# A change to a kernel

A Trainium2 kernel in raw Bass. Each change is traced through the code before it is run; then its result is given, and at the end why.

## The inputs

The reference program's inputs, by name, type and shape:

~~~text
x: float32 [4, 1024, 512]
ctx_1024: float32 [4, 2048, 512]
fside_BxSx1_0: float32 [4, 1024, 1]
L0_attn_wq_w: float32 [512, 512]
L0_attn_wq_b: float32 [512]
L0_attn_wk_w: float32 [512, 512]
L0_attn_wk_b: float32 [512]
L0_attn_wv_w: float32 [512, 512]
L0_attn_wv_b: float32 [512]
L0_attn_vq_w: float32 [512, 512]
L0_attn_vq_b: float32 [512]
L0_attn_vk_w: float32 [512, 512]
L0_attn_vk_b: float32 [512]
L0_attn_vv_w: float32 [512, 512]
L0_attn_vv_b: float32 [512]
L0_attn_wo_w: float32 [512, 512]
L0_attn_wo_b: float32 [512]
L0_xattn_weight: float32 [2048, 512, 2]
L0_xattn_bias: float32 [2048]
L0_ffn_ternary_weight: int32 [512, 512]
L0_ffn_bias: float32 [512]
L0_ffn_act_scale: float32 []
~~~

## The kernel

This version passes the check below. Parts that the changes do not touch are left out, as marked.

~~~python
from contextlib import ExitStack
import concourse.bass as bass
from concourse import mybir
from concourse.alu_op_type import AluOpType as ALU
ACT = mybir.ActivationFunctionType
AX_X = mybir.AxisListType.X
F32 = mybir.dt.float32
F32R = mybir.dt.float32r
BF16 = mybir.dt.bfloat16
I32 = mybir.dt.int32
P = 128
B, S, F = 4, 1024, 512
N = B * S
KC = F // P
HEADS, DH = 32, 16
HALF = S // 2
SCALE = 0.25
PARTS = 2
ROWS = 3 * DH
ROWS_SHIFT = ROWS + PARTS
LANE = 64
QT = S // P
VW = 2 * DH
SLOTS = 2 * HEADS
PAIRS = SLOTS // 2
EPS = 1e-5
ROUND = 1.5 * 2.0 ** 23
QB = 127.0
FINITE = 3.0e38
DMA = 16
def combine(nc, block, sem, mem, x, x_t, room, w_nat, v_t, b_cols, vb_cols, bv_cols, vvb_row, w_hi, w_lo, qk_bias, v_bias, comb_out, bias_out):
    BANKS = 6
    GROUPS = 3 * KC
    with ExitStack() as ctx:
        sb = lambda name, shape, dt: ctx.enter_context(nc.sbuf_tensor(name, shape, dt))
# ... lines 36 to 74 left out
            def term(s, mt, kc):
                return nc.tensor.matmul(bank[(s * KC + mt) % BANKS], wn[s][:, kc, mt * P:(mt + 1) * P],
                                        vt[s][:, kc, :], start=(kc == 0), stop=(kc == KC - 1))
            def group(s, mt):
                if s * KC + mt >= BANKS:
                    pe.wait_ge(comb_out, s * KC + mt - BANKS + 1)
                for kc in range(KC):
                    mm = term(s, mt, kc)
                mm.then_inc(comb, 1)
# ... lines 84 to 145 left out
def load_x_block(sp, x, x_t, i, first):
    sp.dma_start(x["raw"][i][:], x_t.rearrange("(c p) n -> p c n", p=P)[:, :, bass.ds(first, HALF)])\
        .then_inc(x["in"][i], DMA)
def split_x_block(nc, dve, x, i, n, landed):
    dve.wait_ge(x["in"][i], landed)
    nc.vector.tensor_copy(x["hi"][i][:], x["raw"][i][:]).then_inc(x["hi_made"], 1)
    dve.wait_ge(x["hi_made"], n + 1)
    nc.vector.tensor_tensor(x["lo"][i][:], x["raw"][i][:], x["hi"][i][:].bitcast(F32), ALU.subtract)\
        .then_inc(x["made"], 1)
def product3(nc, out, terms, first=True, last=True):
    n = 3 * len(terms)
    i = 0
    for lh, ll, rh, rl in terms:
        for left, right in ((lh, rh), (lh, rl), (ll, rh)):
            mm = nc.tensor.matmul(out, left, right, start=(first and i == 0), stop=(last and i == n - 1))
            i += 1
    return mm
LEAD = 3 * QT
PROJECTED = N // HALF * 3 * KC
OPS = 12 * DMA
MAXES = 2 * PARTS * DMA
def load_op(sp, qk_scr, ops, i, s):
    q, k = [qk_scr[m, :, bass.ds(s * DH, DH), :] for m in range(2)]
    k = k.rearrange("a r (b l n) -> a r b l n", b=2, l=2)
    for lane in range(2):
        r0 = LANE * lane
        for r, (q_part, k_part) in enumerate(((0, 0), (0, 1), (1, 0))):
            rows = slice(r0 + r * DH, r0 + (r + 1) * DH)
            sp.dma_start(ops["q"][i][rows, :, :].bitcast(F32), q[q_part].rearrange("r (b n) -> r b n", b=2))\
                .then_inc(ops["in"][i], DMA)
            sp.dma_start(ops["k"][i][rows, :, :].bitcast(F32), k[k_part, :, :, lane, :]).then_inc(ops["in"][i], DMA)
def store_max(sp, ops, i, b):
    for lane in range(2):
        for part in range(PARTS):
            r = LANE * lane + ROWS + part
            sp.dma_start(ops["q"][i][r:r + 1, b, :].bitcast(F32),
                         ops["max_parts"][i % 2][b][:, part, :].bitcast(F32)).then_inc(ops["max_in"][i][b], DMA)
def score_lane(nc, mem, ops, i, b, t, lane):
    r = slice(LANE * lane, LANE * lane + ROWS)
    return nc.tensor.matmul(mem["pair"][t % 2][:, lane * HALF:(lane + 1) * HALF],
                            ops["q"][i][r, b, t:S:QT], ops["k"][i][r, b, :], start=True, stop=True)
def max_of_unit(nc, dve, mem, ops, b, t, n):
    dve.wait_ge(ops["s1_full"], n + 1)
    nc.vector.tensor_reduce(ops["max"][b][:, t:t + 1], mem["pair"][t % 2][:], AX_X, ALU.max,
                            negate=True).then_inc(ops["maxed"], 1)
def split_max(nc, pool, ops, i, b, n, units, stored=None):
    pool.wait_ge(ops["maxed"], units)
    if stored is not None:
        pool.wait_ge(ops["max_in"][(i - 2) % 4][b], stored)
    pool.sem_inc(ops["waited"], 1)
    m, out = ops["max"][b], ops["max_parts"][i % 2][b]
    nc.gpsimd.tensor_copy(out[:, 0, :], m[:]).then_inc(ops["split_step"], 1)
    pool.wait_ge(ops["split_step"], n + 1)
    nc.gpsimd.tensor_tensor(out[:, 1, :], m[:], out[:, 0, :].bitcast(F32), ALU.subtract).then_inc(ops["split"], 1)
def copy_values(nc, pool, ops, v_sb, s, i):
    values_of = v_sb[:].rearrange("p a f -> p (a f)").rearrange("p (s t d) -> p s t d", s=SLOTS, t=2 * QT)
    pool.sem_inc(ops["waited"], 1)
    nc.gpsimd.tensor_copy(ops["v"][i][:, :, 0:DH], values_of[:, bass.ds(s, 1), :, :]
                          .rearrange("p s t d -> p (s t) d")).then_inc(ops["v_ready"], 1)
def project(nc, block, sem, mem, x, x_t, w_hi, w_lo, qk_bias, v_bias, qk_scr, v_sb, ops, comb_out, bias_out, proj, qk_lo, v_out):
    BLK = N // HALF
    GROUPS = 3 * KC
    UNITS_FROM = BLK - LEAD // GROUPS
    BANKS = 4
    with ExitStack() as ctx:
        sb = lambda name, shape, dt: ctx.enter_context(nc.sbuf_tensor(name, shape, dt))
# ... lines 212 to 268 left out
            def unit(n):
                i, b, t = n // 16, n // QT % 2, n % QT
                if t == 0 and b == 0:
                    pe.wait_ge(ops["in"][i], OPS)
                if n >= 2:
                    pe.wait_ge(ops["maxed"], n - 1)
                score_lane(nc, mem, ops, i, b, t, 0)
                score_lane(nc, mem, ops, i, b, t, 1).then_inc(ops["s1_full"], 1)
# ... lines 277 to 282 left out
        def _(act):
            act.sem_inc(qk_lo, 8)
            act.wait_ge(bias_out, 3)
            with act.Fori(0, BLK // 2) as it:
                for i in range(2):
                    for j in range(2 * KC):
                        act.wait_ge(proj, (it * 2 + i) * GROUPS + j + 1)
                        act.wait_ge(stored[j % 4], ((it * 2 + i) * 2 + j // 4) * (PARTS * DMA) + DMA)
                        nc.scalar.activation(parts[j % 4][:, 0, :], bank[j % BANKS], ACT.Identity,
                                             bias=qk_bias[:, j // KC, j % KC:j % KC + 1]).then_inc(qk_hi, 1)
# ... lines 293 to 325 left out
        def _(pool):
            for b in range(2):
                for i in range(4):
                    pool.sem_inc(ops["max_in"][i][b], DMA)
            pool.wait_ge(v_out, KC + BLK // 2 * KC)
            copy_values(nc, pool, ops, v_sb, 0, 0)
            for n in range(LEAD // QT - 1):
                split_max(nc, pool, ops, n // 2, n % 2, n, n * QT + QT)
def attend(nc, block, sem, mem, qk_scr, v_sb, us_scr, r_scr, on_scr, cw_scr, wo_t, conv_w, x_nat, wo_b, tern_t, norm, late, ops, proj, qk_lo, v_out):
    STEPS = QT
    TILES = 4
    RING = 3
    DEEP = 4
    WIDE_FROM = 2 * STEPS + 5
    with ExitStack() as ctx:
        sb = lambda name, shape, dt: ctx.enter_context(nc.sbuf_tensor(name, shape, dt))
# ... lines 342 to 371 left out
        LAST = SLOTS // 4 - 1
        def load_taps(sp, w):
            sp.dma_start(taps[:], conv_w[bass.ds(w, 1), :, :, :].rearrange("a p (t c) n -> p (a t) (c n)", t=2))\
                .then_inc(taps_in, DMA)
        def score_bank(k, n, j, last):
            wide = (k * STEPS + n - WIDE_FROM) * TILES + j
            if last and wide >= 0:
                return wide_bank[wide % (2 * RING)]
            return s2_bank[(k * (STEPS * TILES) + n * TILES + j) % RING]
# ... lines 381 to 463 left out
            def pv(s, k, n):
                pe.wait_ge(exp_done, s * (STEPS * TILES) + n * TILES + TILES + RING)
                for j in range(TILES):
                    kt = n // 2 + QT // 2 * ((n + j) % 2)
                    mm = nc.tensor.matmul(pv_bank[32 * j:32 * j + 32, :], vop[k % 2][:, j // 2 * QT + kt, :],
                                          probs[n % DEEP][:, j, :], start=(n == 0), stop=(n == STEPS - 1))
                mm.then_inc(pv_step, 1)
# ... lines 471 to 479 left out
                            ready = s * (STEPS * TILES) + n * TILES + j + (2 if cell < 2 else 1)
                            if side == 1 and not (last and ahead >= 4):
                                if unit == QT:
                                    pe.wait_ge(op_in[ahead % 4], (it + ahead // 4 + 1) * OPS)
                                pe.wait_ge(maxed, s * 16 + unit + LEAD - 1)
                                b, t = 1 - unit // QT, unit % QT
                                score_lane(nc, mem, ops, ahead % 4, b, t, (n + 1) % 2)
                                score_lane(nc, mem, ops, ahead % 4, b, t, n % 2).then_inc(s1_full, 1)
                            if n == 0 and j % 2 == 0:
                                pe.wait_ge(max_in[k][j // 2], (it + 1) * MAXES + DMA)
                            s2(k, n, j, last, ready)
                    if n == 1:
                        pe.wait_ge(v_ready, s + 1)
                        pe.wait_ge(pv_out, s + 1)
                    if n > 0:
                        pv(s, k, n - 1)
                    elif not (first and k == 0):
                        pv(s - 1, (k - 1) % 4, STEPS - 1)
            for k in range(4):
                slot(0, k, first=True)
            with pe.Fori(1, LAST) as it:
                for k in range(4):
                    slot(it, k)
            for k in range(4):
                slot(LAST, k, last=True)
            pv(LAST * 4 + 3, 3, STEPS - 1)
        @block.scalar
        def _(act):
            act.sem_inc(exp_done, RING)
            act.sem_inc(pv_step, DEEP)
            act.sem_inc(pv_out, 1)
            for i in range(2):
                act.sem_inc(u_stored[i], DMA)
            def evacuate(s, k, uses):
                act.wait_ge(pv_step, s * STEPS + STEPS + DEEP)
                act.wait_ge(u_stored[k % 2], uses * DMA + DMA)
                nc.scalar.copy(u[k % 2][:], pv_bank).then_inc(pv_out, 1)
            def slots(it, first=False, last=False):
                for k in range(4):
                    s = it * 4 + k
                    for n in range(STEPS):
                        act.wait_ge(pv_step, s * STEPS + n + 1)
                        for j in range(TILES):
                            act.wait_ge(s2_full, s * (STEPS * TILES) + n * TILES + j + 1)
                            nc.scalar.activation(probs[n % DEEP][:, j, :], score_bank(k, n, j, last), ACT.Exp,
                                                 scale=SCALE).then_inc(exp_done, 1)
                            if n == 1 and j == 0 and not (first and k == 0):
                                evacuate(s - 1, (k - 1) % 4, it * 2 + (k - 1) // 2)
            slots(0, first=True)
            with act.Fori(1, LAST) as it:
                slots(it)
            slots(LAST, last=True)
            evacuate(LAST * 4 + 3, 3, LAST * 2 + 1)
        @block.vector
        def _(dve):
            def slot(it, k, first=False, units=16):
                s = it * 4 + k
                for n in range(units):
                    if n % QT == 0:
                        dve.wait_ge(split, s * 2 + n // QT + 2)
                    if n == 2 and k % 2 == 1 and not (first and k == 1):
                        recips(dve, nc, norm, it * 2 + (k - 3) // 2)
                    max_of_unit(nc, dve, mem, ops, 1 - n // QT, n % QT, s * 16 + n + LEAD)
            for k in range(4):
                slot(0, k, first=True)
            with dve.Fori(1, LAST) as it:
                for k in range(4):
                    slot(it, k)
            slot(LAST, 0)
            slot(LAST, 1)
            slot(LAST, 2, units=QT)
            recips(dve, nc, norm, PAIRS - 2)
            dve.wait_ge(late["tern_in"], DMA)
            nc.vector.tensor_scalar(late["tern"][:], late["tern_raw"][:], -1.0, None, ALU.add)\
                .then_inc(late["tern_made"], 1)
            dve.wait_ge(late["wo_in"], DMA)
            dve.wait_ge(late["tern_made"], 1)
            nc.vector.tensor_copy(late["wo_hi"][:], late["wo_raw"][:]).then_inc(late["wo_hi_made"], 1)
            dve.wait_ge(late["wo_hi_made"], 1)
            nc.vector.tensor_tensor(late["wo_lo"][:], late["wo_raw"][:], late["wo_hi"][:].bitcast(F32), ALU.subtract)\
                .then_inc(late["wo_made"], 1)
        @block.gpsimd
        def _(pool):
            def tap_parts(w):
                pool.wait_ge(taps_in, w * DMA + DMA)
                pool.wait_ge(wide_out, w * DMA + DMA)
                pool.sem_inc(waited, 1)
                hi, lo = wide[:, 0:3:2, 0, :], wide[:, 0:3:2, 1, :]
                nc.gpsimd.tensor_copy(hi, taps[:]).then_inc(taps_hi, 1)
                pool.wait_ge(taps_hi, w + 1)
                nc.gpsimd.tensor_tensor(lo, taps[:], hi.bitcast(F32), ALU.subtract).then_inc(taps_lo, 1)
            def both_parts(w):
                hi, lo = wide[:, 1, 0, :], wide[:, 1, 1, :]
                nc.gpsimd.tensor_tensor(both[:], taps[:, 0, :], taps[:, 1, :], ALU.add).then_inc(both_made, 1)
                pool.wait_ge(both_made, w + 1)
                pool.sem_inc(waited, 1)
                nc.gpsimd.tensor_copy(hi, both[:]).then_inc(both_hi, 1)
                pool.wait_ge(both_hi, w + 1)
                pool.wait_ge(taps_lo, w + 1)
                nc.gpsimd.tensor_tensor(lo, both[:], hi.bitcast(F32), ALU.subtract).then_inc(wide_made, 1)
            pool.wait_ge(proj, PROJECTED)
            for i in range(2, 4):
                nc.gpsimd.memset(kop[i][:].bitcast(F32), 1.0).then_inc(ones, 1)
            split_max(nc, pool, ops, 1, 0, 2, LEAD)
            pool.sem_inc(wide_out, DMA)
            pool.sem_inc(norm["parts_stored"], DMA)
            pool.sem_inc(norm["lo_made"], 1)
            def slot(it, k, first=False, last=False):
                s = it * 4 + k
                if not (last and k == 3):
                    pool.wait_ge(pv_step, s * STEPS + DEEP)
                    copy_values(nc, pool, ops, v_sb, s + 1, (k + 1) % 2)
                    use = None if first and k < 1 else (it + (k - 1) // 4) * MAXES + MAXES + DMA
                    split_max(nc, pool, ops, (k + 1) % 4, 1, s * 2 + 3, s * 16 + LEAD + QT, use)
                if k % 2 == 1 and not (first and k == 1):
                    normalise(pool, nc, norm, it * 2 + (k - 3) // 2)
                if k == 0:
                    tap_parts(it)
                if k == 2:
                    both_parts(it)
                if not (last and k >= 2):
                    split_max(nc, pool, ops, (k + 2) % 4, 0, s * 2 + 4, s * 16 + LEAD + 16, it * MAXES + MAXES + DMA)
            for k in range(4):
                slot(0, k, first=True)
            with pool.Fori(1, LAST) as it:
                for k in range(4):
                    slot(it, k)
            for k in range(4):
                slot(LAST, k, last=True)
        return pv_out
def store_out(sp, norm, us_scr, s, i):
    sp.dma_start(us_scr[bass.ds(s, 1), :, :].rearrange("s p n -> p (s n)"), norm["u"][i][:])\
        .then_inc(norm["u_stored"][i], DMA)
def load_pair(sp, norm, us_scr, t):
    for i in range(2):
        sp.wait_ge(norm["u_stored"][i], (t + 1) * DMA + DMA)
    sp.sem_inc(norm["waited"], 1)
    rows = us_scr.rearrange("s (j r) n -> (s j) r n", r=VW)[bass.ds(t * 8, 8), :, :]
    sp.dma_start(norm["sums"][:], rows[:, DH:DH + 1, :].rearrange("a o (h m) -> a (o h) m", m=VW))\
        .then_inc(norm["sums_in"], DMA)
    sp.wait_ge(norm["lo_made"], t + 1)
    sp.sem_inc(norm["waited"], 1)
    sp.dma_start(norm["o"][:], rows[:, 0:DH, :]).then_inc(norm["o_in"], DMA)
def load_recips(sp, norm, r_scr, t):
    rows = r_scr[bass.ds(t * 8, 8), :]
    sp.wait_ge(norm["recips_made"], t + 1)
    sp.sem_inc(norm["waited"], 1)
    sp.dma_start(rows.rearrange("a (h m) -> (a h) m", m=VW), norm["sums"][:]).then_inc(norm["recips_out"], DMA)
    sp.wait_ge(norm["recips_out"], t * DMA + DMA)
    sp.sem_inc(norm["waited"], 1)
    sp.dma_start(norm["den"][:], rows.rearrange("a (o m) -> a o m", o=1).broadcast_to([8, DH, HALF]))\
        .then_inc(norm["o_in"], DMA)
PART_STORES = 4 * DMA
def store_parts(sp, norm, on_scr, two, half):
    sp.wait_ge(norm["lo_made"], two * 2 + half + 2)
    sp.sem_inc(norm["waited"], 1)
    for head in range(2):
        for bl in range(2):
            p0 = 64 * head + VW * bl
            row = (half * 2 + head) * VW
            sp.dma_start(on_scr[:, bass.ds(two, 1), bl, row:row + VW, :].rearrange("a o p n -> p (a o) n"),
                         norm["parts"][p0:p0 + VW, :, :].bitcast(F32)).then_inc(norm["parts_stored"], DMA)
def recips(dve, nc, norm, t):
    dve.wait_ge(norm["sums_in"], t * DMA + DMA)
    nc.vector.reciprocal(norm["sums"][:], norm["sums"][:]).then_inc(norm["recips_made"], 1)
def normalise(pool, nc, norm, t):
    pool.wait_ge(norm["o_in"], t * (2 * DMA) + 2 * DMA)
    nc.gpsimd.tensor_tensor(norm["o"][:], norm["o"][:], norm["den"][:], ALU.mult).then_inc(norm["o_made"], 1)
    pool.wait_ge(norm["o_made"], t + 1)
    pool.wait_ge(norm["parts_stored"], t * PART_STORES + DMA)
    pool.sem_inc(norm["waited"], 1)
    nc.gpsimd.tensor_copy(norm["parts"][:, 0, :], norm["o"][:]).then_inc(norm["hi_made"], 1)
    pool.wait_ge(norm["hi_made"], t + 1)
    nc.gpsimd.tensor_tensor(norm["parts"][:, 1, :], norm["o"][:], norm["parts"][:, 0, :].bitcast(F32), ALU.subtract)\
        .then_inc(norm["lo_made"], 1)
def load_o(sp, late, on_scr, p, n, half):
    b, bl = 2 * p + n % 2, n // 2
    cols = slice(half * (HALF // 2), (half + 1) * (HALF // 2))
    for part, dst in enumerate((late["o_hi"], late["o_lo"])):
        sp.dma_start(dst[:, n % 2 * KC:(n % 2 + 1) * KC, cols].bitcast(F32),
                     on_scr[part, b * KC:(b + 1) * KC, bl, :, cols].rearrange("c p n -> p c n"))\
            .then_inc(late["o_in"][n % 2][half], DMA)
class Steps:
    def __init__(self, engine, sem):
        self.engine, self.sem, self.base, self.n = engine, sem, 0, 0
    def done(self, instruction):
        instruction.then_inc(self.sem, 1)
        self.n += 1
        self.engine.wait_ge(self.sem, self.base + self.n)
def finish(nc, block, sem, attended, mem, us_scr, r_scr, on_scr, cw_scr, norm, late, x_nat, ctx_in, conv_b, z0, ffn_b, act_scale, out):
    TT = S // P
    HF = F // 2
    GATES = (0, 2, 3, 1)
    CONVS = 4 * KC
    TILES = 2 * TT
    RING = 4
    WO_BANKS = (4, 2, 3, 5, 0, 1)
    WO_TILES = ((0, 0), (0, 1), (1, 0), (1, 1), (0, 2), (1, 2), (0, 3), (1, 3)) + \
        tuple((bi, t) for bi in range(2) for t in range(KC, TT))
    ORDER = (tuple(range(TILES)), (0, 1, 2, 3, 4, 5, 8, 9, 6, 10, 11, 7, 12, 13, 14, 15))
    O_AT = ({}, {0: 11, 1: 12, 3: 13, 4: 14, 6: 15})
    R_AT = ({}, {0: 14, 1: 15})
    TURN_AT = ({}, {1: 12, 3: 13, 5: 14, 7: 15})
    FFN_AT = ({}, {0: 11, 3: 12, 4: 13, 6: 14, 8: 15})
    COPY_AT = ({}, {0: 13, 2: 14, 4: 15})
    O_SLOT = {s: s - 6 for s in range(6, CONVS - 3)}
    R_SLOT = {s: s - 4 for s in range(4, CONVS - 3)}
    LAST_BANKS = (7, 4, 5)
    GAP_O, GAP_R, GAP_LAST = {12: 7, 13: 8, 14: 10}, {12: (9, 10), 13: (11,), 15: (12,)}, {13: 9}
    X_AT = {2: 10, 3: 11, 4: 9, 6: 12, 7: 14, 8: 13, 10: 15}
    def wo_tile(pos):
        return WO_TILES[pos]
    def wino_of(p, i):
        return ORDER[p][i] if 0 <= i < TILES and ORDER[p][i] < 2 * KC else None
    def ffn_tile(q):
        return q % 2, q // 4 + (KC if q % 4 < 2 else 0)
    def ffn_of(bi, t):
        return 4 * (t % KC) + (0 if t >= KC else 2) + bi
    place = {}
    def takes(*key):
        place[key] = len(place)
    for p in range(2):
        for i, pos in enumerate(ORDER[p]):
            if i in O_AT[p]:
                takes("ffn", p - 1, O_AT[p][i])
            takes("wo", p, pos)
        for s in range(CONVS):
            if s in O_SLOT:
                takes("ffn", p, O_SLOT[s])
            for slots in (GAP_O, GAP_LAST):
                if s in slots:
                    takes("ffn", p, slots[s])
            if s % 4 >= 2:
                for bi in range(2):
                    takes("ch"[s % 4 - 2], p, s // 4, bi)
    for q in range(11, TILES):
        takes("ffn", 1, q)
    added = {(0, pos): pos for pos in range(TILES)}
    for q in tuple(range(9)) + tuple(X_AT.values()):
        added[(1, q)] = len(added)
    def x2_place(p, q):
        bi, t = ffn_tile(q)
        return place["c" if t >= KC else "h", p, t % KC, bi]
    with ExitStack() as ctx:
        sb = lambda name, shape, dt: ctx.enter_context(nc.sbuf_tensor(name, shape, dt))
        woh, wol, oh, ol, gin = late["wo_hi"], late["wo_lo"], late["o_hi"], late["o_lo"], late["gates"]
        yo = norm["u"]
        yq = [norm["o"], norm["den"]]
        x1 = sb("x1", [P, 2, TT, F + 1], F32)
        over = lambda v, part: nc.alloc_sbuf_tensor_at(f"x_wino{v}{part}", [P, KC, 2, HF], F32R,
                                                       offset=late["first_ops"] + (2 * v + part) * KC * 2 * HF * 4)
        wx = [[over(v, part) if 2 * v + part < 3 else sb(f"x_wino{v}{part}", [P, KC, 2, HF], F32R)
               for part in range(PARTS)] for v in range(3)]
        cw = [sb(f"conv_w{i}", [P, 3, PARTS, KC, P], F32R) for i in range(2)]
        wob, wt = late["wo_bias"], late["tern"]
        ffb = sb("ffn_bias", [P, F], F32)
        z0s = sb("z0s", [P, B, TT], F32)
        cb = sb("conv_bias", [P, CONVS], F32)
        y = [sb(f"y{i}", [P, F], F32) for i in range(RING)]
        xi = [sb(f"x_int{i}", [P, F], BF16) for i in range(2)]
        xit = [sb(f"x_int_t{i}", [P, KC, P], BF16) for i in range(2)]
        ones = sb("ones_sq", [P, P], BF16)
        ident = sb("ident", [P, P], BF16)
        sc = sb("scale", [P, 6], F32)
        stats = sb("stats", [P, RING, 6], F32)
        mv = sb("mean_var", [P, RING, 2], F32)
        veps = sb("var_eps", [P, RING], F32)
        nmean = sb("neg_mean", [P, RING], F32)
        rstd = sb("rstd", [P, RING], F32)
        nmr = sb("neg_mean_rstd", [P, RING], F32)
        power = sb("minus_half", [P, 1], F32)
        eps = sb("eps", [P, 1], F32)
        zero = sb("zero", [P, 1], F32)
        unround = sb("minus_round", [P, 1], F32)
        bank = mem["banks"]
        xw = late["x_first"]
        const_in = sem("const_in")
        z0_in = sem("z0_in")
        cw_in = [sem(f"conv_w_in{i}") for i in range(2)]
        x_in = [sem(f"x_in{i}") for i in range(TILES)]
        x_wob = sem("x_wob_made")
        wo_full = sem("wo_full")
        wo_out = sem("wo_out")
        pad_made = sem("pad_made")
        wx_first = sem("x_wino_first")
        wx_last = sem("x_wino_last")
        wx_hi = sem("x_wino_hi")
        wx_made = sem("x_wino_made")
        c_in = [sem(f"c_in{g}") for g in range(4)]
        conv_full = sem("conv_full")
        gate_in = sem("gate_in")
        gate_out = sem("gate_out")
        cell_made = sem("cell_made")
        tanh_made = sem("tanh_made")
        h_made = sem("h_made")
        y_round = sem("y_round")
        xi_made = sem("xi_made")
        x2b_made = sem("x2b_made")
        tp_full = sem("tp_full")
        tp_out = sem("tp_out")
        ffn_full = sem("ffn_full")
        ffn_out = sem("ffn_out")
        stored = [sem(f"out_stored{i}") for i in range(2)]
        var_made = sem("var_made")
        prep = sem("prep")
        pow_made = sem("pow_made")
        rstd_made = sem("rstd_made")
        normed = sem("normed")
        const_made = sem("const_made")
        link = sem("link")
        def tmp(bi, c, v):
            return gin[:, c % 2, v, bi * HF:(bi + 1) * HF]
        def ffn_bank(p, q):
            return bank[LAST_BANKS[(q - 11) % 3] if p == 1 and q > 11 else 7]
        def x_at(bi, t):
            return x1[:, bi, t, 1:F + 1]
        @block.sync
        def _(sp):
            def load_x(p, bi, t):
                sp.dma_start(x_at(bi, t), x_nat[2 * p + bi, t * P:(t + 1) * P, :]).then_inc(x_in[bi * TT + t], DMA)
            def next_x(q):
                sp.wait_ge(ffn_out, q + 1)
                load_x(1, *ffn_tile(q))
            def load_ctx(p, m, g):
                row = (GATES[g] * KC + m) * P
                sp.dma_start(gin[:, g, :, :], ctx_in[2 * p:2 * p + 2, row:row + P, :].rearrange("b p f -> p b f"))\
                    .then_inc(c_in[g], DMA)
            def load_w(n):
                sp.dma_start(cw[n % 2][:].rearrange("p v a c n -> p (v a c n)").bitcast(F32), cw_scr[n % CONVS])\
                    .then_inc(cw_in[n % 2], DMA)
            def store(p, q):
                bi, t = ffn_tile(q)
                sp.wait_ge(normed, place["ffn", p, q] + 1 + RING)
                sp.dma_start(out[2 * p + bi, t * P:(t + 1) * P, :], yo[q % 2][:]).then_inc(stored[q % 2], DMA)
            def next_o(p, n, half):
                sp.wait_ge(wo_full, p * TILES + (4 * n - 4 if n < 2 else ((2, 7), (4, 8))[n - 2][half]))
                load_o(sp, late, on_scr, p, n, half)
            def first_ctx(p):
                for g in range(2):
                    sp.wait_ge(wx_made, 2 * p * KC + (6, 8)[g])
                    load_ctx(p, 0, g)
            def next_ctx(p, s):
                m, g = s // 4, s % 4
                if m == KC - 1 or g < 2:
                    return
                if g == 2:
                    sp.wait_ge(cell_made, p * KC + m + 1)
                    load_ctx(p, m + 1, 2)
                    sp.wait_ge(tanh_made, p * KC + m + 1)
                    sp.wait_ge(var_made, place["c", p, m, 1] + 1)
                    load_ctx(p, m + 1, 0)
                else:
                    sp.wait_ge(h_made, p * KC + m + 1)
                    load_ctx(p, m + 1, 1)
                    sp.wait_ge(var_made, place["h", p, m, 1] + 1)
                    load_ctx(p, m + 1, 3)
            def convs(p):
                for s in range(CONVS):
                    if s + 2 < CONVS:
                        sp.wait_ge(conv_full, p * CONVS + s + 1)
                        load_w(p * CONVS + s + 2)
                    if s > 0:
                        next_ctx(p, s - 1)
                    if p == 0 and s == 1:
                        store_parts(sp, norm, on_scr, PAIRS // 2 - 1, 1)
                        sp.wait_ge(norm["parts_stored"], PAIRS * PART_STORES + DMA)
                        for half in range(2):
                            next_o(1, 0, half)
                    if p == 0 and s == 4:
                        for half in range(2):
                            next_o(1, 1, half)
                    if s >= 6:
                        store(p, s - 6)
                        if p == 0:
                            next_x(s - 6)
            sp.wait_ge(attended, SLOTS + 1)
            sp.wait_ge(late["cw_stored"], CONVS * DMA + DMA)
            for pos in range(4, 8):
                load_x(0, *wo_tile(pos))
            sp.dma_start(z0s[:], z0).then_inc(z0_in, DMA)
            for pos in range(8, 10):
                load_x(0, *wo_tile(pos))
            for n in range(2, 4):
                next_o(0, n, 0)
            for pos in range(10, TILES):
                load_x(0, *wo_tile(pos))
            load_pair(sp, norm, us_scr, PAIRS - 1)
            for n in range(2, 4):
                next_o(0, n, 1)
            for n in range(2):
                load_w(n)
            for dst, src in ((sc[:, 0:1], act_scale.broadcast_to([P, 1])), (cb[:], conv_b),
                             (ffb[:], ffn_b.broadcast_to([P, F]))):
                sp.dma_start(dst, src).then_inc(const_in, DMA)
            sp.wait_ge(wo_out, 4)
            for g in range(2, 4):
                load_ctx(0, 0, g)
            load_recips(sp, norm, r_scr, PAIRS - 1)
            first_ctx(0)
            convs(0)
            for n in range(CONVS, CONVS + 2):
                sp.wait_ge(conv_full, n - 1)
                load_w(n)
            next_x(10)
            store(0, 10)
            next_x(11)
            sp.wait_ge(var_made, place["h", 0, KC - 1, 1] + 1)
            for g in range(2, 4):
                load_ctx(1, 0, g)
            next_o(1, 2, 0)
# ... lines 890 to 908 left out
        def _(pool):
            G = nc.gpsimd
# ... lines 911 to 913 left out
            def inv_std(*key):
                n = place[key]
                r = n % RING
                pool.wait_ge(var_made, n + 1)
                G.tensor_tensor(veps[:, r:r + 1], mv[:, r, 1:2], eps[:], ALU.add).then_inc(prep, 1)
                pool.wait_ge(prep, n + 1)
                G.tensor_tensor(rstd[:, r:r + 1], veps[:, r:r + 1], power[:], ALU.pow).then_inc(pow_made, 1)
                pool.wait_ge(pow_made, n + 1)
                G.tensor_scalar(nmr[:, r:r + 1], mv[:, r, 0:1], rstd[:, r:r + 1], -1.0, ALU.mult, ALU.mult)\
                    .then_inc(rstd_made, 1)
            def add_wob(p, bi, t):
                pool.wait_ge(x_in[bi * TT + t], (p if (bi, t) in WO_TILES[:KC] else p + 1) * DMA)
                G.tensor_tensor(x_at(bi, t), x_at(bi, t), wob[:], ALU.add).then_inc(x_wob, 1)
            def add_wob_first(i):
                pool.wait_ge(late["x_in"], KC * DMA)
                pool.wait_ge(late["wo_bias_in"], DMA)
                G.tensor_tensor(xw[:, i, :], xw[:, i, :], wob[:], ALU.add).then_inc(x_wob, 1)
            def add_ffb(p, q):
                pool.wait_ge(xi_made, p * TILES + q + 1)
                bi, t = ffn_tile(q)
                G.tensor_tensor(x_at(bi, t), x_at(bi, t), ffb[:], ALU.add).then_inc(x2b_made, 1)
            def pad(p):
                G.tensor_copy(x1[:, :, :, 0:1], z0s[:, 2 * p:2 * p + 2, :].rearrange("p b (t a) -> p b t a", a=1))\
                    .then_inc(pad_made, 1)
            def last_term(p, w):
                bi, c = wo_tile(w)
                pool.wait_ge(normed, place["wo", p, w] + 1 + RING)
                if c >= 2:
                    pool.wait_ge(wx_made, 2 * p * KC + WO_TILES.index((bi, c - 2)) + 1)
                elif p == 1:
                    pool.wait_ge(h_made, KC)
                    pool.wait_ge(tanh_made, KC)
                G.tensor_tensor(tmp(bi, c, 1), x1[:, bi, c, 2:F + 1:2], x1[:, bi, c, 1:F + 1:2], ALU.subtract)\
                    .then_inc(wx_last, 1)
            def wo_stage(p):
                for i, pos in enumerate(ORDER[p]):
                    if p == 0 and 4 <= i + 3 < TILES:
                        add_wob(0, *wo_tile(i + 3))
                    if p == 1 and i in X_AT:
                        add_wob(1, *ffn_tile(X_AT[i]))
                    if i in O_AT[p]:
                        inv_std("ffn", p - 1, O_AT[p][i])
                    if i in R_AT[p]:
                        add_ffb(p - 1, R_AT[p][i])
                    inv_std("wo", p, pos)
                    if wino_of(p, i - 1) is not None:
# ... lines 960 to 1002 left out
        def _(act):
            A = nc.scalar
            act.sem_inc(normed, RING)
            def apply(dst, *key):
                n = place[key]
                r = n % RING
                act.wait_ge(rstd_made, n + 1)
                A.activation(dst, y[r][:], ACT.Identity, bias=nmr[:, r:r + 1], scale=rstd[:, r:r + 1]).then_inc(normed, 1)
            def integers(p, q):
                act.wait_ge(y_round, p * TILES + q + 1)
                if p * TILES + q >= 2:
                    act.wait_ge(tp_full, p * TILES + q - 1)
                A.activation(xi[q % 2][:], yq[q % 2][:], ACT.Identity, bias=unround[:, 0:1]).then_inc(xi_made, 1)
            def copy_turned(p, q):
                act.wait_ge(tp_full, p * TILES + q + 1)
                if p * TILES + q >= 2:
                    act.wait_ge(ffn_full, p * TILES + q - 1)
                A.copy(xit[q % 2][:].rearrange("p c n -> p (c n)"), bank[6].bitcast(BF16)[:, 0:F]).then_inc(tp_out, 1)
            def apply_ffn(p, q):
                n = p * TILES + q
                if n >= 2:
                    act.wait_ge(stored[q % 2], n // 2 * DMA)
                apply(yo[q % 2][:], "ffn", p, q)
            def high_parts(p, w):
                bi, c = wo_tile(w)
                n = 2 * p * KC + w
                if p == 1:
                    act.wait_ge(conv_full, CONVS)
                act.wait_ge(normed, place["wo", p, w] + 1 + RING)
                act.wait_ge(pad_made, p + 1)
                A.copy(wx[1][0][:, c, bi, :], x1[:, bi, c, 1:F + 1:2]).then_inc(wx_hi, 1)
                for v, made in ((0, wx_first), (2, wx_last)):
                    act.wait_ge(made, n + 1)
                    A.copy(wx[v][0][:, c, bi, :], tmp(bi, c, v // 2)).then_inc(wx_hi, 1)
            def wo_stage(p):
                for i, pos in enumerate(ORDER[p]):
                    if i in COPY_AT[p]:
                        copy_turned(p - 1, COPY_AT[p][i])
                    if i in R_AT[p]:
                        integers(p - 1, R_AT[p][i])
                    if i in O_AT[p]:
                        apply_ffn(p - 1, O_AT[p][i])
                    apply(x_at(*wo_tile(pos)), "wo", p, pos)
                    if wino_of(p, i - 1) is not None:
                        high_parts(p, wino_of(p, i - 1))
# ... lines 1048 to 1101 left out
        def _(pe):
            def turn(p, q):
                n = p * TILES + q
                pe.wait_ge(xi_made, n + 1)
                if n > 0:
                    pe.wait_ge(tp_out, n)
                for kc in range(KC):
                    mm = nc.tensor.transpose(bank[6].bitcast(BF16)[:, kc * P:(kc + 1) * P],
                                             xi[q % 2][:, kc * P:(kc + 1) * P], ident[:])
                mm.then_inc(tp_full, 1)
# ... lines 1112 to 1124 left out
            def wo_stage(p):
                for pos in range(TILES):
                    if pos in FFN_AT[p]:
                        ffn(p - 1, FFN_AT[p][pos])
                    if pos in TURN_AT[p]:
                        turn(p - 1, TURN_AT[p][pos])
                    bi, t = wo_tile(pos)
                    n = bi + (2 if t >= KC else 0)
# ... lines 1133 to 1141 left out
            def conv_block(p, s, c):
                n = p * CONVS + s
                into = (mem["pair"][s % 2][:, 0:HALF], bank[4 + s % 2], mem["pair"][s % 2][:, HALF:2 * HALF])
                if s == 0:
                    pe.wait_ge(wx_made, 2 * p * KC + WO_TILES.index((1, c)) + 1)
                for v in range(3):
                    mm = product3(nc, into[v], [
                        (cw[n % 2][:, v, 0, c, :], cw[n % 2][:, v, 1, c, :],
                         wx[v][0][:, c, :, :].rearrange("p b i -> p (b i)"),
                         wx[v][1][:, c, :, :].rearrange("p b i -> p (b i)"))], c == 0, c == KC - 1)
                if c == KC - 1:
                    mm.then_inc(conv_full, 1)
# ... lines 1154 to 1185 left out
        def _(dve):
            V = nc.vector
            steps = Steps(dve, link)
            def start_norm(source, *key):
                n = place[key]
                r = n % RING
                dve.wait_ge(normed, n + 1)
                source(y[r][:])
                steps.done(V.bn_stats(stats[:, r, :], y[r][:]))
                V.bn_aggr(mv[:, r, :], stats[:, r, :]).then_inc(var_made, 1)
            def rounded(p, q):
                n = p * TILES + q
                bi, t = ffn_tile(q)
                dve.wait_ge(normed, x2_place(p, q) + 1 + RING)
                if n >= 2:
                    dve.wait_ge(xi_made, n - 1)
                steps.done(V.tensor_scalar(yq[q % 2][:], x_at(bi, t), sc[:, 2:3], QB, ALU.mult, ALU.min))
                V.tensor_scalar(yq[q % 2][:], yq[q % 2][:], -QB, ROUND, ALU.max, ALU.add).then_inc(y_round, 1)
            def out_of_wo(p, pos):
                bi, t = wo_tile(pos)
                def source(dst):
                    dve.wait_ge(wo_full, p * TILES + pos + 1)
                    dve.wait_ge(x_wob, added[p, ffn_of(bi, t) if p else pos] + 1)
                    x = xw[:, pos, :] if p == 0 and pos < KC else x_at(bi, t)
                    V.tensor_tensor(dst, bank[WO_BANKS[pos % 6]], x, ALU.add).then_inc(wo_out, 1)
                    dve.wait_ge(wo_out, p * TILES + ORDER[p].index(pos) + 1)
                start_norm(source, "wo", p, pos)
            def out_of_ffn(p, q):
                bi, t = ffn_tile(q)
                def source(dst):
                    dve.wait_ge(ffn_full, p * TILES + q + 1)
                    dve.wait_ge(x2b_made, p * TILES + q + 1)
                    V.scalar_tensor_tensor(out=dst, in0=ffn_bank(p, q), scalar=sc[:, 5:6], in1=x_at(bi, t),
                                           op0=ALU.mult, op1=ALU.add).then_inc(ffn_out, 1)
                    dve.wait_ge(ffn_out, p * TILES + q + 1)
                start_norm(source, "ffn", p, q)
            def first_term(p, w):
                bi, c = wo_tile(w)
                dve.wait_ge(normed, place["wo", p, w] + 1 + RING)
                dve.wait_ge(pad_made, p + 1)
                if c >= 2:
                    dve.wait_ge(wx_made, 2 * p * KC + WO_TILES.index((bi, c - 2)) + 1)
                elif p == 1:
                    dve.wait_ge(h_made, KC)
                    dve.wait_ge(tanh_made, KC)
                    dve.wait_ge(conv_full, CONVS)
                V.tensor_tensor(tmp(bi, c, 0), x1[:, bi, c, 0:F:2], x1[:, bi, c, 1:F + 1:2], ALU.subtract)\
                    .then_inc(wx_first, 1)
            def low_parts(p, w):
                bi, c = wo_tile(w)
                n = 2 * p * KC + w
                dve.wait_ge(wx_hi, 3 * n + 1)
                V.tensor_tensor(wx[1][1][:, c, bi, :], x1[:, bi, c, 1:F + 1:2], wx[1][0][:, c, bi, :].bitcast(F32),
                                ALU.subtract)
                dve.wait_ge(wx_first, n + 1)
                for i, v in enumerate((0, 2)):
                    dve.wait_ge(wx_hi, 3 * n + 2 + i)
                    low = V.tensor_tensor(wx[v][1][:, c, bi, :], tmp(bi, c, v // 2), wx[v][0][:, c, bi, :].bitcast(F32),
                                          ALU.subtract)
                low.then_inc(wx_made, 1)
            def wo_stage(p):
                for i, pos in enumerate(ORDER[p]):
                    if i in O_AT[p]:
                        out_of_ffn(p - 1, O_AT[p][i])
                    if i in R_AT[p]:
                        rounded(p - 1, R_AT[p][i])
                    out_of_wo(p, pos)
                    if p == 0 and i == 9:
# ... lines 1254 to 1260 left out
            def constants():
                dve.wait_ge(const_in, 3 * DMA)
                steps.done(V.tensor_scalar(sc[:, 1:2], sc[:, 0:1], 1e-5, None, ALU.max))
                steps.done(V.reciprocal(sc[:, 2:3], sc[:, 1:2]))
                steps.done(V.tensor_scalar(sc[:, 3:4], sc[:, 1:2], FINITE, None, ALU.min))
                steps.done(V.tensor_tensor(sc[:, 4:5], sc[:, 0:1], sc[:, 0:1], ALU.is_equal))
                steps.done(V.tensor_tensor(sc[:, 5:6], sc[:, 3:4], sc[:, 4:5], ALU.mult))
# ... lines 1268 to 1304 left out
                            def source(dst):
                                steps.done(V.tensor_tensor(dst, value, x_at(bi, t), ALU.add))
# ... lines 1307 to 1320 left out
_INS = ["x", "x_t", "wq", "wk", "wv", "vq_t", "vk_t", "vv_t", "wq_b", "wk_b", "wv_b", "vq_b", "vk_b", "vv_b",
        "wo_t", "wo_b", "conv_w", "conv_b", "z0", "ctx", "tern_t", "ffn_b", "act_scale"]
def build(nc, a, out):
    scr = lambda name, shape, dt: nc.dram_tensor(name, shape, dt, kind="Internal").ap()
# ... lines 1325 to 1329 left out
    with ExitStack() as ctx:
        pair = [ctx.enter_context(nc.psum_tensor(f"psum{i}", [P, 2 * HALF], F32)) for i in range(4)]
# ... lines 1332 to 1336 left out
        with nc.sbuf_tensor("values", [P, N // P, F], F32) as v_sb, ExitStack() as early:
            first_ops = (nc.sbuf_base + 31) // 32 * 32
            sb = lambda name, shape, dt: early.enter_context(nc.sbuf_tensor(name, shape, dt))
            sem = lambda name: early.enter_context(nc.semaphore(name))
# ... lines 1341 to 1360 left out
            with ExitStack() as weights:
                sb = lambda name, shape, dt: weights.enter_context(nc.sbuf_tensor(name, shape, dt))
# ... lines 1363 to 1379 left out
            with ExitStack() as keep:
                sb = lambda name, shape, dt: keep.enter_context(nc.sbuf_tensor(name, shape, dt))
                sem = lambda name: keep.enter_context(nc.semaphore(name))
# ... lines 1383 to 1400 left out
                late = {
# ... lines 1402 to 1411 left out
                    "wo_bias": keep.enter_context(nc.sbuf_tensor("wo_bias", [P, F], F32)),
                    "tern": keep.enter_context(nc.sbuf_tensor("tern", [P, KC, F], BF16)),
# ... lines 1414 to 1427 left out
def kernel(**inputs):
# ... lines 1429 to 1432 left out
    L = "L0_attn_"
# ... lines 1434 to 1454 left out
    for name in _INS:
        v = np.ascontiguousarray(arrays[name])
        given[f"in_{name}_dram"] = v
        aps[name] = nc.dram_tensor(f"in_{name}_dram", v.shape, mybir.dt.from_np(v.dtype), kind="ExternalInput").ap()
    out = nc.dram_tensor("out_0_dram", (B, S, F), F32, kind="ExternalOutput").ap()
# ... lines 1460 to 1463 left out
~~~

## The check

Each version is built for the chip and then run in the instruction-level simulator with its race detector on. The run must end, and the outputs must be finite and agree with the reference within bounds. A version can fail by a data race, a semaphore race, a deadlock, NaN or inf, wrong values, a read of memory that it has not written, or a refusal by the build. The simulator fills memory that was never written with NaN and refuses most reads of bytes that still belong to an earlier tile.

## Change 1, to the kernel above

~~~diff
--- before.py
+++ after.py
@@ -677,16 +677,16 @@
     WO_TILES = ((0, 0), (0, 1), (1, 0), (1, 1), (0, 2), (1, 2), (0, 3), (1, 3)) + \
         tuple((bi, t) for bi in range(2) for t in range(KC, TT))
     ORDER = (tuple(range(TILES)), (0, 1, 2, 3, 4, 5, 8, 9, 6, 10, 11, 7, 12, 13, 14, 15))
-    O_AT = ({}, {0: 11, 1: 12, 3: 13, 4: 14, 6: 15})
-    R_AT = ({}, {0: 14, 1: 15})
-    TURN_AT = ({}, {1: 12, 3: 13, 5: 14, 7: 15})
-    FFN_AT = ({}, {0: 11, 3: 12, 4: 13, 6: 14, 8: 15})
-    COPY_AT = ({}, {0: 13, 2: 14, 4: 15})
+    O_AT = ({}, {1: 11, 2: 12, 4: 13, 5: 14, 7: 15})
+    R_AT = ({}, {1: 14, 2: 15})
+    TURN_AT = ({}, {2: 12, 4: 13, 6: 14, 8: 15})
+    FFN_AT = ({}, {0: 11, 4: 12, 5: 13, 7: 14, 9: 15})
+    COPY_AT = ({}, {1: 13, 3: 14, 5: 15})
     O_SLOT = {s: s - 6 for s in range(6, CONVS - 3)}
     R_SLOT = {s: s - 4 for s in range(4, CONVS - 3)}
     LAST_BANKS = (7, 4, 5)
     GAP_O, GAP_R, GAP_LAST = {12: 7, 13: 8, 14: 10}, {12: (9, 10), 13: (11,), 15: (12,)}, {13: 9}
-    X_AT = {2: 10, 3: 11, 4: 9, 6: 12, 7: 14, 8: 13, 10: 15}
+    X_AT = {2: 10, 3: 9, 4: 11, 6: 12, 7: 13, 8: 14, 10: 15}
     def wo_tile(pos):
         return WO_TILES[pos]
     def wino_of(p, i):
~~~

### Trace

1. Hunk lines in order. `O_AT` moves FFN norms 11..15 from indices 0,1,3,4,6 to 1,2,4,5,7 (DVE, Pool, Activation, `place`). `R_AT` moves rounding and `add_ffb` of 14, 15 to 1, 2. `TURN_AT` moves bank 6 transposes 12..15 to pos 2,4,6,8. `FFN_AT` keeps 11 at 0 and moves 12..15 to 4,5,7,9 (bank 7). `COPY_AT` moves 13..15 to 1,3,5 (`xit`). `X_AT` reorders the `wob` adds to 10,9,11,12,13,14,15 (`x_wob`, `added`).

2. Do the ring numbers still match the execution order? `place` runs `takes("ffn", p - 1, O_AT[p][i])` before `takes("wo", p, pos)`, and all three engines test `O_AT` before the wo work. With wo0 = k: f11 k+1, w1 k+2, f12 k+3, w2 k+4, w3 k+5, f13 k+6, w4 k+7, f14 k+8, w5 k+9, w8 k+10, f15 k+11. `y`, `mv` and `rstd` slots follow n % 4 on every engine, so no slot is renumbered on one side only.

3. Do the `x_wob` thresholds arrive? `added` holds 16 + 9 entries first, then 10:25, 9:26, 11:27, 12:28, 13:29, 14:30, 15:31. Consumers through `ffn_of`: index 4 needs q=10 (added at 2), index 5 needs 11 (at 4), index 8 needs 14 (at 8, before its own `inv_std`), index 10 needs 12 (at 6), index 11 needs 15 (at 10), indices 14 and 15 need 9 and 13 (at 3 and 7). Each add precedes its use.

4. Is x reloaded in time? `next_x` waits `ffn_out, q + 1`. Those come from DVE at 1,2,4,5,7 for 11..15; Pool adds at 4,6,7,8,10. Tile 9 is loaded in `convs` at s=15. No add waits on a later DVE index. The reload still follows the FFN read of the tile.

5. Activation at index 1: `copy_turned(0,13)` needs `tp_full` 14, the turn at PE pos 4, which sits behind `ffn(0,12)`. Reuse of bank 7 for 12 needs the read of 11, DVE index 1, whose wait is `normed >= k+2`, meaning k-3 applied: already so before the stage. Activation index 0 has applied wo0, so a `first_term` of tile 0 is not held either. No cycle.

6. Middle and last copies. Copy 14 at index 3 needs turn 14 at pos 6, behind `ffn(13)` at pos 5 and the read of 12 at DVE index 2 (`normed >= k+4`, k-1 applied). Copy 15 at index 5 needs turn 15 at pos 8, behind `ffn(14)` at pos 7 and the read of 13 at DVE index 4 (`normed >= k+7`, k+2 applied; Activation does wo1 at index 1). Wo 6 and 7 reuse banks of wo 0 and 1, read at DVE 0 and 1. `xit` is guarded by `ffn_full` 12, 13, 14, all reached earlier.

7. FFN 15 now follows wo 8 on PE, and DVE takes wo 8 at index 6 and FFN 15 at 7, the same order. Wo 8 needs `next_o(1, 2, 0)`, printed after `next_x(11)`; that needs `ffn_out` 12 at DVE index 1 and then `wo_full` 18. Both are met before pos 8. The remaining SP lines are left out.

8. Rounding: `rounded(0,14)` at DVE 1 needs `xi_made` 13, and 15 at DVE 2 needs 14; `GAP_R` handles 12 and an earlier integer 13 is not shown. Pool's `add_ffb(14)` at 1 waits for integers 14 behind copy 13, whose dependency in step 5 has no Pool item of index 1 or later. The sum lands before DVE 5 reads it.

9. Turn 12 moves behind wo 1. Could copy 12, absent from `COPY_AT`, hang? Conv 15 fills `pair[1]` and bank 5; wo 0 uses bank 4, wo 1 uses bank 2, so wo 1 must follow the evacuation of conv 15. If Activation waited for copy 12 before work of its own that this evacuation needs, a cycle would arise. Those lines (convs, wo_stage) are left out; nothing printed shows such an order.

10. PSUM: bank 6 is touched by turn and copy with `tp_full` and `tp_out`; bank 7 by FFN and its read; wo banks never include 6 or 7. The shift brings no two users of one bank × quadrant together, the unit the Trainium skill's PSUM page asks to guard.

11. Weighing: no count or slot is broken in the printed lines. The riskiest item is turn 12 behind wo 1, a possible hang resting on unseen lines; the riskiest new access, the add on tile 11, is closed by `next_x` waiting `ffn_out` and `add_wob` waiting `x_in`. The forecast is a pass.

Verdict before the run: it passes the check (chance of passing: 72 in 100).

### Result

The version passed the check. It also gave the right result on a Trainium2 chip.

## Why change 1 passed

A near version failed with a data race:

~~~text
RaceCondition: Single-core race (core 0)
READ(x1) without proper synchronization with prior op WRITE(x1) which is Pool instruction #714, but this READ is only synchronized with Pool instructions through #713.
Prior Instruction I-7621 :  PL TensorTensor wait:S[x_in10]>=32 out=[dt.float32@x1_set+5131:[[8208, 128], [1, 512]]] in=[dt.float32@x1_set+5131:[[8208, 128], [1, 512]], dt.float32@wo_bias_set:[[512, 128], [1, 512]]] op=AluOpType.add  update:S[x_wob_made]++1
[cut]
~~~

From that version to this one:

~~~diff
--- before.py
+++ after.py
@@ -680,5 +680,5 @@
     O_AT = ({}, {1: 11, 2: 12, 4: 13, 5: 14, 7: 15})
     R_AT = ({}, {1: 14, 2: 15})
-    TURN_AT = ({}, {1: 12, 4: 13, 6: 14, 8: 15})
+    TURN_AT = ({}, {2: 12, 4: 13, 6: 14, 8: 15})
     FFN_AT = ({}, {0: 11, 4: 12, 5: 13, 7: 14, 9: 15})
     COPY_AT = ({}, {1: 13, 3: 14, 5: 15})
@@ -687,5 +687,5 @@
     LAST_BANKS = (7, 4, 5)
     GAP_O, GAP_R, GAP_LAST = {12: 7, 13: 8, 14: 10}, {12: (9, 10), 13: (11,), 15: (12,)}, {13: 9}
-    X_AT = {2: 10, 4: 11, 3: 9, 6: 12, 8: 14, 7: 13, 10: 15}
+    X_AT = {2: 10, 3: 9, 4: 11, 6: 12, 7: 13, 8: 14, 10: 15}
     def wo_tile(pos):
         return WO_TILES[pos]
~~~

The fragile spot is the count in `x_wob`. `for q in tuple(range(9)) + tuple(X_AT.values())` numbers the adds in the order the dict is written, while Pool issues them by key, through `if p == 1 and i in X_AT`. DVE waits only for `added[p, ffn_of(bi, t) if p else pos] + 1`. That count names the right add only if both orders agree, a rule that comes from the code.

Here the keys ascend: 10:25, 9:26, 11:27, 12:28, 13:29, 14:30, 15:31, and Pool runs the same sequence. DVE index 5 reads FFN tile 11 after waiting for 28, which is that tile's own add.

The near version wrote `4: 11, 3: 9`, giving 11 the number 26 and a wait for 27. Pool does tile 9 first, so the 27th increment is tile 9's add. The message fits: `x_in10` and offset 5131 = 10 * 513 + 1 name (1, 2), which `ffn_of` maps to 11. The read was ordered only through Pool #713, and the add is #714. `8: 14, 7: 13` had the same flaw: 14 waited for 30, which tile 13's add reaches. The printed message names only tile 11, so a failure from that pair is not shown. The repair also moves turn 12 from position 1 to 2 in `TURN_AT`; that transpose neither reads `x1` nor changes an `x_wob` count, so it is not the fault in the message.

The trace in hindsight. The forecast was right. Step 3 decided it: its numbers 25 to 31 and its add indices are both correct, and side by side they show the two orders agree. It asked only whether the thresholds arrive and whether each add precedes its use, and never stated that literal order must equal key order. Step 11 named the add on tile 11 as the riskiest new access, but closed it with the reload's waits (`ffn_out`, `x_in`) and not with the count in `x_wob` that orders the read after the add. Steps 7, 8 and 9 leaned in part on left-out lines; the pass settles the doubt in step 9 about turn 12 behind wo 1, and the one in step 8 about integer 13.

To carry over. When a schedule dict is reordered and its `.values()` also number semaphore increments, check that the written order equals the order in which the engine meets the keys, and match each wait count to the very increment it is meant to name.
